# A change to a kernel

A Trainium2 kernel in raw Bass. Each change is traced through the code before it is run; then its result is given, and at the end why.

## The inputs

From the reference program:

~~~python
kernel_name = 'mk_lm_tower_d2_tok_ids768_r4_847d4d'
~~~

The reference program's inputs, by name, type and shape:

~~~text
x: int32 [64, 128]
itok_BS_0_255: int32 [64, 128]
mask_BS_i1_0: int32 [64, 128]
itok_BS_0_511: int32 [64, 128]
L0_tok_word_table: float32 [7500, 192]
L0_tok_demo_table: float32 [64, 192]
L0_tok_posi_table: float32 [128, 192]
L0_tok_seg_table: float32 [2, 192]
L0_tok_ln_gamma: float32 [192]
L0_tok_ln_beta: float32 [192]
L0_attn_Wqkv_w: float32 [576, 192]
L0_attn_Wqkv_b: float32 [576]
L0_attn_Wproj_w: float32 [192, 192]
L0_attn_Wproj_b: float32 [192]
L0_ffn_gate_w: float32 [192, 4]
L0_ffn_gate_b: float32 [4]
L0_ffn_gate_center: float32 [4]
L0_ffn_w1: float32 [4, 192, 768]
L0_ffn_b1: float32 [4, 768]
L0_ffn_w2: float32 [4, 768, 192]
L0_ffn_b2: float32 [4, 192]
L1_attn_W_in: float32 [768, 192]
L1_attn_conv_w: float32 [384, 4]
L1_attn_conv_b: float32 [384]
L1_attn_W_xproj: float32 [44, 384]
L1_attn_W_dt: float32 [384, 12]
L1_attn_b_dt: float32 [384]
L1_attn_A_log: float32 [384, 16]
L1_attn_D_param: float32 [384]
L1_attn_W_out: float32 [192, 384]
L1_ffn_router_w: float32 [192, 8]
L1_ffn_router_b: float32 [8]
L1_ffn_w1: float32 [8, 192, 768]
L1_ffn_b1: float32 [8, 768]
L1_ffn_w2: float32 [8, 768, 192]
L1_ffn_b2: float32 [8, 192]
~~~

## The kernel

This version passes the check below. Parts that the changes do not touch are left out, as marked.

~~~python
from contextlib import ExitStack
import concourse.bass as bass
from concourse import mybir
ALU = mybir.AluOpType
ACT = mybir.ActivationFunctionType
AX = mybir.AxisListType.X
F32 = mybir.dt.float32
BF16 = mybir.dt.bfloat16
I32 = mybir.dt.int32
U32 = mybir.dt.uint32
P = 128
B = 64
C = 192
CR = C - P
G = 4
NG = B // G
TOK = G * P
HEADS, HD = 12, 16
RG = 4
HC = HEADS // RG
# ... lines 21 to 29 left out
    def sem(self, name):
        self.sems.append(self.enter_context(self.nc.semaphore(name)))
        return self.sems[-1]
# ... lines 33 to 47 left out
class LayerNorm:
    def __init__(self, nc, ctx, name, eps, K):
        self.nc, self.eps, self.const, self.go = nc, eps, K.mhalf, K.go
        sb = lambda n, s: ctx.enter_context(nc.sbuf_tensor(f"{name}_{n}", s, F32))
        sem = lambda n: ctx.sem(f"{name}_{n}")
# ... lines 53 to 58 left out
    def stats(self, dve, g, src):
# ... lines 60 to 65 left out
    def rstd(self, pool, g):
        pool.wait_ge(self.mv_done, g * G + G)
        stand_alone(pool, self.go)
        pool.tensor_scalar(self.ve[:, :], self.mv[:, :, 1], self.eps, None, ALU.add).then_inc(self.eps_done, 1)
        pool.wait_ge(self.eps_done, g + 1)
        pool.tensor_tensor(self.rs[:, :], self.ve[:, :], self.const[:, 0:G], ALU.pow).then_inc(self.rs_done, 1)
    def normalise(self, dve, g, src, dst, done):
        dve.wait_ge(self.rs_done, g + 1)
        for j in range(G):
            dve.tensor_scalar(dst(j), src(j), self.mv[:, j, 0:1], self.rs[:, j:j + 1],
                              ALU.subtract, ALU.mult).then_inc(done, 1)
def constants(nc, ctx, A):
    sb = lambda n, s, dt=F32: ctx.enter_context(nc.sbuf_tensor(n, s, dt))
    sem = lambda n: ctx.sem(n)
    K = type("Constants", (), {})()
    K.ident = sb("ident", [P, P])
    K.identb = sb("identb", [P, P], BF16)
    K.mhalf = sb("mhalf", [P, G])
    K.ones = sb("ones", [P, P])
    K.go = sem("stand_alone")
    K.software = [sem(f"software_dma{b}") for b in range(12)]
    zeroed, made = sem("const_zeroed"), sem("const_made")
    with nc.Block() as block:
        @block.gpsimd
        def _(pool):
            pool.memset(K.ident[:, :], 0.0).then_inc(zeroed, 1)
# ... lines 92 to 99 left out
def attention_phase(nc, A, H, bank, K, X0, X1):
    with Phase(nc) as ctx:
        sb = lambda n, s, dt=F32: ctx.enter_context(nc.sbuf_tensor(n, s, dt))
        sem = lambda n: ctx.sem(n)
# ... lines 104 to 124 left out
        V = [sb(f"V{i}", [P, G, HEADS, 32]) for i in range(2)]
        qT = [sb(f"qT{i}", [P, HC, TOK]) for i in range(2)]
        NE = 4
        mx = sb("mx", [P, NE, HC])
        S = sb("S", [P, NE, HC, P])
        ST = sb("ST", [P, NE, HC, P])
        OT = sb("OT", [P, 2, HC, P])
# ... lines 132 to 150 left out
        OB = (5, 2)
# ... lines 152 to 204 left out
        with nc.Block() as block:
# ... lines 206 to 220 left out
            first = lambda g: isinstance(g, int) and g == 0
# ... lines 222 to 229 left out
            def _(sp):
# ... lines 231 to 233 left out
                for X, r, w in ((X0, R0, C + 1), (X1, R1, C + 1)):
                    rows = X.rearrange("(q p r) c -> q p r c", r=r, p=P)
                    for q in range(X.shape[0] // (P * r)):
                        sp.dma_start(rows[q, :, :, :], zeros[:, 0:r, 0:w]).then_inc(s_clr, 16)
# ... lines 238 to 241 left out
            def pool_front(pool, g):
# ... lines 243 to 252 left out
                pool.tensor_tensor(xn[:, :, :], xn[:, :, :], gam[:, :].unsqueeze(1).to_broadcast([P, G, C]),
                                   ALU.mult).then_inc(s_gam, 1)
# ... lines 255 to 257 left out
                pool.tensor_tensor(h1[:, :, :], xn[:, :, :], bet[:, :].unsqueeze(1).to_broadcast([P, G, C]),
                                   ALU.add).then_inc(s_h1, 1)
# ... lines 260 to 265 left out
            def dve_front(dve, g):
                later = not isinstance(g, int) or g > 0
                def onehots():
# ... lines 269 to 272 left out
                    dve.tensor_scalar(oh_d[:, :], did[:, :], col[0:66, 1:2], mul3[:, :], ALU.is_equal,
                                      ALU.mult).then_inc(s_onehot, 1)
                def embed():
                    dve.wait_ge(s_word, g * 64 + 64)
                    for b in range(2):
                        dve.wait_ge(s_embps, g * 2 + b + 1)
                        dve.tensor_tensor(emb[:, 2 * b:2 * b + 2, :],
                                          bank[:, 6 + b, 0:2 * C].rearrange("p (j c) -> p j c", j=2),
                                          word[:, 2 * b:2 * b + 2, :], ALU.add).then_inc(s_emb, 1)
# ... lines 282 to 294 left out
            def dve_unit(dve, g, u):
# ... lines 296 to 302 left out
                dve.tensor_tensor(S[:, u % NE, :, :], s_ps,
                                  mx[:, u % NE, :].unsqueeze(2).to_broadcast([P, HC, P]),
                                  ALU.subtract).then_inc(s_sub, 1)
            def dve_norm_att(dve, g, j):
# ... lines 307 to 313 left out
                dve.tensor_tensor(at[:, j % 2, :].rearrange("p (h d) -> p h d", h=HEADS), O[:, :, 0:HD],
                                  ri[:, j % 2, :].unsqueeze(2).to_broadcast([P, HEADS, HD]),
                                  ALU.mult).then_inc(s_at, 1)
            def dve_residual(dve, g, j):
# ... lines 318 to 322 left out
                dve.tensor_tensor(hs, hs, bank[:, OB[j % 2], 256:256 + C].unsqueeze(1), ALU.add).then_inc(s_out, 1)
# ... lines 324 to 338 left out
            def act_keep(act, g):
                act.wait_ge(s_h1, g + 1)
                act.copy(H[:, bass.ds(g * G, G), :], h1[:, :, :]).then_inc(s_h1kept, 1)
            def act_zT(act, g):
# ... lines 343 to 345 left out
                act.copy(zTa[:, :], bank[:, 6, :]).then_inc(s_zT, 1)
                act.wait_ge(s_zTps, g * 2 + 2)
                act.copy(zTb[0:CR, :], bank[0:CR, 7, :]).then_inc(s_zT, 1)
            def act_q(act, g, i, k):
                act.wait_ge(s_qps, g * 5 + k + 1)
                if k < HC:
                    act.copy(qT[i][:, k, :], bank[:, 6 + k % 2, :]).then_inc(s_q, 1)
# ... lines 353 to 356 left out
            def act_exp(act, g, u):
                act.wait_ge(s_sub, g * UN + u + 1)
                act.activation(S[:, u % NE, :, :], S[:, u % NE, :, :], ACT.Exp, scale=HD ** -0.5).then_inc(s_exp, 1)
            def act_pT(act, g, u):
                n = g * UN + u
                act.wait_ge(s_pT, n + 1)
                act.copy(ST[:, u % NE, :, :], bank[:, 3 + u % 2, 0:HC * P].rearrange("p (c k) -> p c k", c=HC)).then_inc(s_pTc, 1)
            def act_OT(act, g, j):
# ... lines 365 to 368 left out
                act.copy(OT[:, j % 2, :, :], bank[:, OB[j % 2], 0:HC * P].rearrange("p (c q) -> p c q", c=HC)).then_inc(s_OT, 1)
            def act_aT(act, g, j):
                n = g * G + j
                act.wait_ge(s_aT, n + 1)
                act.copy(aTa[:, j % 2, :], bank[:, OB[j % 2], 0:P]).then_inc(s_aTc, 1)
                act.copy(aTb[0:CR, j % 2, :], bank[0:CR, OB[j % 2], P:2 * P]).then_inc(s_aTc, 1)
# ... lines 375 to 398 left out
            def pe_embed(pe, g):
# ... lines 400 to 403 left out
                for b in range(2):
                    for j in (2 * b, 2 * b + 1):
# ... lines 406 to 408 left out
                        mm = pe.matmul(o, oh_d[:, sl], ds_t[:, :], start=False, stop=True)
                    mm.then_inc(s_embps, 1)
            def pe_zT(pe, g):
                pe.wait_ge(s_z, g * G + G)
                pe.wait_ge(s_emb, g * 2 + 2)
                for j in range(G):
                    mm = pe.transpose(bank[:, 6, j * P:(j + 1) * P], z[:, j, 0:P], K.ident[:, :])
                mm.then_inc(s_zTps, 1)
                for j in range(G):
                    mm = pe.transpose(bank[0:CR, 7, j * P:(j + 1) * P], z[:, j, P:C], K.ident[:, :])
                mm.then_inc(s_zTps, 1)
            def pe_q(pe, g, k):
# ... lines 421 to 428 left out
                else:
                    for j in (2 * (k - HC), 2 * (k - HC) + 1):
# ... lines 431 to 433 left out
                        mm = pe.matmul(o, zTb[:, sl], wq_b[:, :], start=False, stop=True)
                    mm.then_inc(s_qps, 1)
            def pe_scores(pe, g, u, i):
# ... lines 437 to 443 left out
                for c in range(HC):
                    q = qT[i][32 * r:32 * r + HD, c, j * P:(j + 1) * P]
                    mm = pe.matmul(bank[:, u % 2, c * P:(c + 1) * P], q, q, start=False, stop=(c == HC - 1))
                mm.then_inc(s_sc, 1)
            def pe_probsT(pe, g, u):
# ... lines 449 to 452 left out
                for c in range(HC):
                    mm = pe.transpose(bank[:, 3 + u % 2, c * P:(c + 1) * P], S[:, u % NE, c, :], K.ident[:, :])
                mm.then_inc(s_pT, 1)
            def pe_pv(pe, g, u, i):
# ... lines 457 to 463 left out
                for c in range(HC):
                    h = RG * c + r
                    mm = pe.matmul(bank[32 * r:32 * r + 32, OB[j % 2], c * P:(c + 1) * P], V[i][:, j, h, :], ST[:, u % NE, c, :],
                                   start=True, stop=True)
                if r == RG - 1:
                    mm.then_inc(s_pv, 1)
            def pe_O(pe, g, j):
                pe.wait_ge(s_OT, g * G + j + 1)
                for c in range(HC):
                    mm = pe.transpose(bank[:, OB[j % 2], c * P:(c + 1) * P], OT[:, j % 2, c, :], K.ident[:, :])
                mm.then_inc(s_O, 1)
            def pe_aT(pe, g, j):
                pe.wait_ge(s_at, g * G + j + 1)
                pe.transpose(bank[:, OB[j % 2], 0:P], at[:, j % 2, 0:P], K.ident[:, :])
                pe.transpose(bank[0:CR, OB[j % 2], P:2 * P], at[:, j % 2, P:C], K.ident[:, :]).then_inc(s_aT, 1)
# ... lines 479 to 484 left out
            def pe_body(pe, g, nxt, i, units):
                for u in units:
# ... lines 487 to 493 left out
                    if nxt is not None:
                        if u == 1:
                            pe_embed(pe, nxt)
                        elif u == 9:
                            pe_zT(pe, nxt)
# ... lines 499 to 502 left out
            def _(pe):
                pe_embed(pe, 0)
                pe_zT(pe, 0)
# ... lines 506 to 508 left out
def expert_tiles_of(E, top):
    return top * B * P // TOK + E - 1
def expert_phase(nc, name, A, H, bank, K, E, top, center, X, Y, out=None):
    NT = expert_tiles_of(E, top)
    NJ = B * P // TOK
    with Phase(nc) as ctx:
        sb = lambda n, s, dt=F32: ctx.enter_context(nc.sbuf_tensor(f"{name}_{n}", s, dt))
        sem = lambda n: ctx.sem(f"{name}_{n}")
# ... lines 517 to 529 left out
def router_pass(nc, name, A, H, bank, K, E, Z, L):
    with Phase(nc) as ctx:
        sb = lambda n, s, dt=F32: ctx.enter_context(nc.sbuf_tensor(f"{name}r_{n}", s, dt))
        sem = lambda n: ctx.sem(f"{name}r_{n}")
# ... lines 534 to 536 left out
        zTa, zTb = [sb(f"zTa{b}", [P, TOK]) for b in two], [sb(f"zTb{b}", [CR + 1, TOK]) for b in two]
        lgT = [sb(f"lgT{b}", [E, TOK]) for b in two]
        ln = [LayerNorm(nc, ctx, f"{name}_ln{b}", 1e-5, K) for b in two]
        loaded, ones = sem("loaded"), sem("ones")
# ... lines 541 to 549 left out
        with nc.Block() as block:
# ... lines 551 to 556 left out
            def _(pool):
                def body(i, first, last):
                    for b in two:
                        ln[b].rstd(pool, i)
                pairs(pool, body)
            @block.vector
            def _(dve):
                def rows(i, b):
                    return lambda j: H[:, bass.ds((i * 2 + b) * G + j, 1), :].rearrange("p a c -> p (a c)")
                def norm(i, b, first):
                    g = i * 2 + b
                    if not first:
                        dve.wait_ge(s_zTps, (g - 1) * 2)
                        dve.wait_ge(s_kept, g - 1)
                    ln[b].normalise(dve, i, rows(i, b), lambda j: z[b][:, j, :], s_z)
                def body(i, first, last):
                    ln[1].stats(dve, i, rows(i, 1))
                    norm(i, 0, first)
                    if not last:
                        ln[0].stats(dve, i + 1, rows(i + 1, 0))
                    norm(i, 1, first)
                for b in two:
                    dve.memset(zTb[b][CR:CR + 1, :], 1.0).then_inc(ones, 1)
                ln[0].stats(dve, 0, rows(0, 0))
                pairs(dve, body)
            @block.scalar
            def _(act):
                def zT(i, b, first):
                    g = i * 2 + b
                    act.wait_ge(s_z, g * G + G)
                    act.copy(Z[:, bass.ds(g * G, G), :], z[b][:, :, :]).then_inc(s_kept, 1)
                    if not first:
                        act.wait_ge(s_lT, g - 1)
                    act.wait_ge(s_zTps, g * 2 + 1)
                    act.copy(zTa[b][:, :], bank[:, 3 * b, :]).then_inc(s_zT, 1)
                    act.wait_ge(s_zTps, g * 2 + 2)
                    act.copy(zTb[b][0:CR, :], bank[0:CR, 3 * b + 1, :]).then_inc(s_zT, 1)
                def lT(i, b):
                    act.wait_ge(s_lT, i * 2 + b + 1)
                    act.copy(lgT[b][:, :], bank[0:E, 3 * b + 2, :]).then_inc(s_lTc, 1)
                def keep(i, b):
                    g = i * 2 + b
                    act.wait_ge(s_lg, g + 1)
                    act.copy(L[:, :, bass.ds(g * G, G)], bank[:, 3 * b + 2, 0:G * E].rearrange("p (j e) -> p e j", j=G)).then_inc(s_L, 1)
                def body(i, first, last):
                    zT(i, 0, first)
                    if not first:
                        lT(i - 1, 1)
                        keep(i - 1, 0)
                    zT(i, 1, first)
                    lT(i, 0)
                    if not first:
# ... lines 609 to 614 left out
            def _(pe):
                def transposes(i, b, first):
                    g = i * 2 + b
                    pe.wait_ge(s_z, g * G + G)
                    if not first:
                        pe.wait_ge(s_zT, (g - 1) * 2)
                    for j in range(G):
                        mm = pe.transpose(bank[:, 3 * b, j * P:(j + 1) * P], z[b][:, j, 0:P], K.ident[:, :])
                    mm.then_inc(s_zTps, 1)
                    for j in range(G):
                        mm = pe.transpose(bank[0:CR, 3 * b + 1, j * P:(j + 1) * P], z[b][:, j, P:C], K.ident[:, :])
                    mm.then_inc(s_zTps, 1)
                def logits(i, b, first):
                    g = i * 2 + b
                    pe.wait_ge(s_zT, g * 2 + 2)
                    if not first:
# ... lines 631 to 633 left out
                def back(i, b):
                    pe.wait_ge(s_lTc, i * 2 + b + 1)
                    stand_alone(pe, K.go)
                    for j in range(G):
                        mm = pe.transpose(bank[:, 3 * b + 2, j * E:(j + 1) * E], lgT[b][:, j * P:(j + 1) * P], K.ident[0:E, 0:E])
                    mm.then_inc(s_lg, 1)
                def body(i, first, last):
                    transposes(i, 1, first)
                    if not first:
                        back(i - 1, 1)
                    logits(i, 0, first)
# ... lines 645 to 647 left out
                    logits(i, 1, first)
                pe.wait_ge(loaded, 48)
                pe.wait_ge(ones, 2)
# ... lines 651 to 653 left out
def routing(nc, name, A, bank, K, E, top, center, NT, NJ, L, pos_i, wgt, ex_i):
    with Phase(nc) as ctx:
        sb = lambda n, s, dt=F32: ctx.enter_context(nc.sbuf_tensor(f"{name}q_{n}", s, dt))
        sem = lambda n: ctx.sem(f"{name}q_{n}")
# ... lines 658 to 678 left out
        with nc.Block() as block:
# ... lines 680 to 697 left out
            def _(pe):
# ... lines 699 to 702 left out
                pe.matmul(bank[:, 1, 0:E * B], K.ones[:, :], a, start=True, stop=True).then_inc(s_rank, 1)
            @block.vector
            def _(dve):
# ... lines 706 to 711 left out
                step(dve.tensor_scalar(prio[:, :], row[:, 0:E], -1.0, float(E), ALU.mult, ALU.add))
                step(dve.tensor_scalar(lim[:, :], row[:, 0:NJ], float(TOK), None, ALU.mult))
# ... lines 714 to 716 left out
                if center:
                    dve.wait_ge(s_cen, 16)
                    step(dve.tensor_tensor(L[:, :, :], L[:, :, :], cen[:, :].unsqueeze(2).to_broadcast([P, E, B]), ALU.subtract))
                for k in range(top):
# ... lines 721 to 724 left out
                    step(dve.tensor_tensor(tmp[:, :, :], tmp[:, :, :], pb, ALU.mult))
                    step(dve.reduce_max(pm[:, :], over_e(tmp[:, :, :]), AX))
                    step(dve.tensor_tensor(oh[:, k, :, :], pb, pm[:, :].unsqueeze(1).to_broadcast([P, E, B]), ALU.is_equal))
                    if k == 0 and top == 2:
                        step(dve.scalar_tensor_tensor(L[:, :, :], oh[:, 0, :, :], -1.0e30, L[:, :, :], ALU.mult, ALU.add))
                if top == 2:
                    step(dve.tensor_tensor(posf[:, :], m[:, 1, :], m[:, 0, :], ALU.subtract))
                    dve.sem_inc(s_dif, 1)
                    step(dve.tensor_tensor(Aall[:, :, :], oh[:, 0, :, :], oh[:, 1, :, :], ALU.add))
# ... lines 734 to 736 left out
                if top == 2:
                    dve.wait_ge(s_exp, 1)
                    step(dve.tensor_scalar(den[:, :], ew[:, :], 1.0, None, ALU.add))
                    step(dve.reciprocal(wgt[:, 0, :], den[:, :]))
                    step(dve.tensor_tensor(wgt[:, 1, :], ew[:, :], wgt[:, 0, :], ALU.mult))
# ... lines 742 to 744 left out
                step(dve.tensor_tensor_scan(flat(incl), flat(keep), flat(cnt), 0.0, ALU.mult, ALU.add))
                step(dve.tensor_tensor(flat(pos), bank[:, 0, 0:E * B], flat(incl), ALU.add))
                step(dve.tensor_tensor(flat(pos), flat(pos), flat(cnt), ALU.subtract))
# ... lines 748 to 751 left out
                step(dve.tensor_tensor_scan(tincl[:, :], one[:, :], tiles[:, :], 0.0, ALU.mult, ALU.add))
                step(dve.tensor_tensor(tbase[:, :], tincl[:, :], tiles[:, :], ALU.subtract))
                step(dve.scalar_tensor_tensor(pos[:, :, :], tbase[:, :].unsqueeze(2).to_broadcast([P, E, B]), float(TOK),
                                              pos[:, :, :], ALU.mult, ALU.add))
                for k in range(top):
                    step(dve.tensor_tensor(tmp[:, :, :], oh[:, k, :, :], pos[:, :, :], ALU.mult))
# ... lines 758 to 763 left out
def scatter_rows(nc, name, K, top, Z, pos_i, X):
    with Phase(nc) as ctx:
        sb = lambda n, s, dt=F32: ctx.enter_context(nc.sbuf_tensor(f"{name}s_{n}", s, dt))
        sem = lambda n: ctx.sem(f"{name}s_{n}")
# ... lines 768 to 793 left out
        with nc.Block() as block:
            @block.scalar
            def _(act):
                def pair(i):
                    for b in range(2):
# ... lines 799 to 801 left out
                        for t in st[b]:
                            act.copy(t[:, :, 0:C], Z[:, bass.ds(i * (2 * G) + b * G, G), :]).then_inc(s_st, 1)
# ... lines 804 to 819 left out
def expert_tiles(nc, name, A, bank, K, NT, ex_i, X, Y):
    with Phase(nc) as ctx:
        sb = lambda n, s, dt=F32: ctx.enter_context(nc.sbuf_tensor(f"{name}t_{n}", s, dt))
        sem = lambda n: ctx.sem(f"{name}t_{n}")
# ... lines 824 to 832 left out
        xTa, xTb = [sb(f"xTa{b}", [P, TOK]) for b in two], [sb(f"xTb{b}", [CR + 1, TOK]) for b in two]
        h = [sb(f"h{b}", [P, HK, TOK]) for b in two]
        s_w, s_x = ([sem(f"{n}{b}") for b in two] for n in ("w_in", "x_in"))
        s_yout = ctx.software(K, 2)
        s_ones, s_xTps, s_xT, s_h, s_gelu, s_yps, s_y = (
            sem(n) for n in ("ones", "xTps_ready", "xT_ready", "hidden_ready", "gelu_ready", "yps_ready", "y_ready"))
        Xv = X.rearrange("(s p j) c -> p s (j c)", p=P, j=G)
        Yv = None if homing else Y.rearrange("(s p j) c -> p s (j c)", p=P, j=G)
        W1, B1, W2, B2 = (A[f"{name}_{n}"] for n in ("w1", "b1", "w2", "b2"))
        YB = (5, 6)
# ... lines 843 to 853 left out
        with nc.Block() as block:
# ... lines 855 to 898 left out
            def _(dve):
# ... lines 900 to 907 left out
                def out(i, b):
# ... lines 909 to 911 left out
                    for j in range(G):
                        dve.wait_ge(s_yps, s * G + j + 1)
                        dve.tensor_tensor(y[b][:, j, :], bank[:, YB[j % 2], 0:C], b2[b][:, :], ALU.add).then_inc(s_y, 1)
# ... lines 915 to 943 left out
            def _(pe):
                def transposes(i, b):
# ... lines 946 to 949 left out
                    for j in range(G):
                        mm = pe.transpose(bank[:, 0, j * P:(j + 1) * P], x[b][:, j, 0:P], K.ident[:, :])
                    mm.then_inc(s_xTps, 1)
                    for j in range(G):
                        mm = pe.transpose(bank[0:CR, 1, j * P:(j + 1) * P], x[b][:, j, P:C], K.ident[:, :])
                    mm.then_inc(s_xTps, 1)
                def first(i, b):
# ... lines 957 to 966 left out
                def second(i, b):
                    s = i * 2 + b
                    pe.wait_ge(s_gelu, s * HK + HK)
                    for j in range(G):
                        if j >= 2 or not (isinstance(i, int) and i == 0 and b == 0):
                            pe.wait_ge(s_y, s * G + j - 1)
                        for m in range(HK):
                            mm = pe.matmul(bank[:, YB[j % 2], 0:C], h[b][:, m, j * P:(j + 1) * P], w2[b][:, m, :],
                                           start=(m == 0), stop=(m == HK - 1))
                        mm.then_inc(s_yps, 1)
                pe.wait_ge(s_ones, 2)
                transposes(0, 0)
                first(0, 0)
                transposes(0, 1)
                second(0, 0)
                with pe.Fori(1, NT // 2) as i:
                    first(i - 1, 1)
                    transposes(i, 0)
                    second(i - 1, 1)
                    first(i, 0)
                    transposes(i, 1)
                    second(i, 0)
                first(NT // 2 - 1, 1)
# ... lines 990 to 992 left out
                if NT % 2:
                    first(NT // 2, 0)
                    second(NT // 2, 0)
def combine(nc, name, H, top, wgt, Y, out):
    with Phase(nc) as ctx:
        sb = lambda n, s, dt=F32: ctx.enter_context(nc.sbuf_tensor(f"{name}c_{n}", s, dt))
        sem = lambda n: ctx.sem(f"{name}c_{n}")
# ... lines 1000 to 1003 left out
        rows = out.rearrange("(t p) c -> p t c", p=P)
        Yv = Y[0:top * B * P, :].rearrange("(t p k) c -> p t (k c)", p=P, k=top)
        with nc.Block() as block:
            @block.sync
            def _(sp):
                def load(g, b):
                    sp.dma_start(yg[b][:, :, :, :].rearrange("p j k c -> p j (k c)"), Yv[:, bass.ds(g * G, G), :]).then_inc(s_in[b], 16)
                def groups(i, more):
                    for b in range(2):
# ... lines 1013 to 1015 left out
                        sp.dma_start(rows[:, part, :], H[:, part, :]).then_inc(stored, 16)
# ... lines 1017 to 1025 left out
            def _(dve):
                def add(i, b):
                    g = i * 2 + b
                    dve.wait_ge(s_in[b], i * 16 + 16)
                    for k in range(top):
                        for j in range(G):
# ... lines 1032 to 1034 left out
                            dve.scalar_tensor_tensor(hs, yg[b][:, j, k, :], wgt[:, k, bass.ds(g * G + j, 1)], hs,
                                                     ALU.mult, ALU.add).then_inc(s_add, 1)
                for b in range(2):
                    add(0, b)
                with dve.Fori(1, NG // 2) as i:
                    for b in range(2):
                        add(i, b)
def mamba_phase(nc, A, H, bank, K, Y, BCd):
    with Phase(nc) as ctx:
        sb = lambda n, s, dt=F32: ctx.enter_context(nc.sbuf_tensor(f"m_{n}", s, dt))
        sem = lambda n: ctx.sem(f"m_{n}")
        two = range(2)
        DC, NS, TAPS, R = 3, 16, 4, 12
        NQ, QN = 8, 2
# ... lines 1049 to 1060 stand in the diff
        BY_POOL = (0, 5, 7, 9, 11, 12, 13, 15)
        pool_reads = lambda n: sum(k < n for k in BY_POOL)
        reads = lambda n: DC * (n - pool_reads(n))
        READS, POOL_READS = reads(NS), pool_reads(NS)
        of_q = lambda q: range(q * QN, (q + 1) * QN)
        FIRST_POOL = [min((n % QN for n in of_q(q) if n in BY_POOL), default=None) for q in range(NQ)]
        FIRST_DVE = [min((n % QN for n in of_q(q) if n not in BY_POOL), default=None) for q in range(NQ)]
# ... lines 1068 to 1076 left out
        zTa, low = sb("zTa", [P, TOK]), sb("low", [P, TOK])
        zTb = low[0:CR, :]
        xp = sb("xp", [P, DC, G, PW])
        z = sb("z", [P, G, C])
        xc = [sb(f"xc{d}", [P, DC, TOK]) for d in two]
        r = sb("r", [P, DC, TOK])
        ys = r
# ... lines 1084 to 1089 stand in the diff
        Cb = [sb(f"Cb{b}", [P, QN, TOK]) for b in range(RC)]
        NX, AHEAD, LAG = 8, 2, 3
        xh = [sb(f"xh{b}", [P, DC, TOK]) for b in range(NX)]
        ln = LayerNorm(nc, ctx, "m_ln", 1e-5, K)
        loaded, s_Ac = sem("loaded"), sem("A_ready")
        mrs, s_mrs = sb("mrs", [P, G]), sem("mean_rstd")
        s_got, s_added, s_z, s_zTps, s_zT = (sem(n) for n in ("rows_in", "rows_added", "z_ready", "zTps_ready", "zT_ready"))
# ... lines 1097 to 1104 stand in the diff
        s_gy, s_ops, s_out = sem("gated_ready"), sem("outps_ready"), sem("res_ready")
        def seqs(t):
            return t.rearrange("p (b t) -> p b t", b=G)
        def later(g, d=0):
            return not isinstance(g, int) or g > 0 or d > 0
        with nc.Block() as block:
            @block.vector
            def _(dve):
# ... lines 1113 to 1115 left out
                for c in range(DC):
                    for k in range(TAPS):
                        dve.tensor_scalar(dg[:, c, k, :], K.ident[:, :], cw[:, c, k:k + 1], None, ALU.mult)
                    dve.tensor_scalar(dgD[:, c, :], K.ident[:, :], Dp[:, c:c + 1], None, ALU.mult)
                dve.wait_ge(s_Ac, 1)
                dve.tensor_scalar(Ac[:, :, :], Ac[:, :, :], -1.0, None, ALU.mult)
# ... lines 1122 to 1139 left out
        def chain(g, d, norm=True, first=False):
# ... lines 1141 to 1144 left out
            def dve_rows(dve):
                hs = H[:, bass.ds(gl * G, G), :]
                dve.wait_ge(s_got, (gl + 1) * 16)
                dve.tensor_tensor(hs, hs, z[:, :, :], ALU.add).then_inc(s_added, 1)
            def dve_stats(dve):
                dve.wait_ge(s_added, gl + 1)
                stand_alone(dve, K.go)
                ln.stats(dve, gl, hh)
            def pool_rstd(pool):
                ln.rstd(pool, gl)
                pool.wait_ge(ln.rs_done, gl + 1)
                stand_alone(pool, K.go)
                pool.tensor_tensor(mrs[:, :], ln.mv[:, :, 0], ln.rs[:, :], ALU.mult).then_inc(s_mrs, 1)
                pool.wait_ge(s_mrs, gl * 2 + 1)
                stand_alone(pool, K.go)
                pool.tensor_scalar(mrs[:, :], mrs[:, :], -1.0, None, ALU.mult).then_inc(s_mrs, 1)
            def act_norm(act):
                act.wait_ge(s_mrs, gl * 2 + 2)
                for j in range(G):
                    act.activation(z[:, j, :], hh(j), ACT.Identity, bias=mrs[:, j:j + 1], scale=ln.rs[:, j:j + 1]).then_inc(s_z, 1)
            def pe_zT(pe, i):
# ... lines 1166 to 1172 stand in the diff
                for j in range(G):
                    o, v = (bank[:, NB, j * P:(j + 1) * P], z[:, j, 0:P]) if i == 0 else (bank[0:CR, NB, j * P:(j + 1) * P], z[:, j, P:C])
                    mm = pe.transpose(o, v, K.ident[:, :])
                mm.then_inc(s_zTps, 1)
            def act_zT(act, i):
                if i == 0 and not first:
                    act.wait_ge(s_zps, gl * DC)
                act.wait_ge(s_zTps, gl * 2 + 1 + i)
                if i == 0:
                    act.copy(zTa[:, :], bank[:, NB, :]).then_inc(s_zT, 1)
                else:
                    act.copy(zTb, bank[0:CR, NB, :]).then_inc(s_zT, 1)
            def pe_x(pe, c):
# ... lines 1186 to 1190 left out
                pe.matmul(bank[:, NB, :], win_a[:, m], zTa[:, :], start=True, stop=False)
                pe.matmul(bank[:, NB, :], win_b[:, m], zTb, start=False, stop=True).then_inc(s_xps, 1)
            def act_x(act, c):
# ... lines 1194 to 1196 left out
                act.copy(xp[:, c, :, TAPS - 1:TAPS - 1 + P], seqs(bank[:, NB, :])).then_inc(s_xp, 1)
            def pe_gate(pe, c):
# ... lines 1199 to 1203 left out
                pe.matmul(bank[:, NB, :], win_a[:, m], zTa[:, :], start=True, stop=False)
                pe.matmul(bank[:, NB, :], win_b[:, m], zTb, start=False, stop=True).then_inc(s_zps, 1)
            def act_gate(act, c):
                act.wait_ge(s_zps, g * DC + c + 1)
                if c == 0 and deep:
                    act.wait_ge(s_gy, g * DC)
                act.copy(gz[:, c, :], bank[:, NB, :]).then_inc(s_zc, 1)
            def pe_conv(pe, c):
                if c:
                    pe.wait_ge(s_cv, s * DC + c)
# ... lines 1214 to 1220 stand in the diff
                mm.then_inc(s_cvps, 1)
# ... lines 1222 to 1228 stand in the diff
                act.wait_ge(s_cv, s * DC + DC)
                act.activation(xc[d][:, :, :], xc[d][:, :, :], ACT.Silu).then_inc(s_xc, 1)
                if d == 1:
                    act.wait_ge(s_zc, g * DC + DC)
                    act.activation(gz[:, :, :], gz[:, :, :], ACT.Silu).then_inc(s_gz, 1)
                act.preload_act_table_set("natural_log_exp_and_others")
            def pe_proj(pe):
# ... lines 1236 to 1240 left out
                for c in range(DC):
                    mm = pe.matmul(bank[PB:PB + PJ, NB, :], wx[:, c, :], xc[d][:, c, :], start=(c == 0), stop=(c == DC - 1))
                mm.then_inc(s_pjps, 1)
            def act_pj(act):
                act.wait_ge(s_pjps, s + 1)
                if not first:
                    act.wait_ge(s_dtps, s * DC)
                    act.wait_ge(s_BCw, s * 16)
                act.copy(low[PB:PB + PJ, :], bank[PB:PB + PJ, NB, :]).then_inc(s_pj, 1)
            def pe_dt(pe, c):
                if c == 0:
                    pe.wait_ge(s_pj, s + 1)
                else:
                    pe.wait_ge(s_abs, s * 2 * DC + 2 * c)
                pe.matmul(bank[:, NB, :], wdt[:, c * P:(c + 1) * P], low[PD:PD + R, :], start=True, stop=True).then_inc(s_dtps, 1)
# ... lines 1256 to 1262 stand in the diff
                        act.wait_ge(s_ops, g * 2)
                act.activation(e[d][:, c, :], bank[:, NB, :], ACT.Abs, bias=bdt[:, c:c + 1]).then_inc(s_abs, 1)
                act.activation(r[:, c, :], bank[:, NB, :], ACT.Relu, bias=bdt[:, c:c + 1]).then_inc(s_abs, 1)
            def act_e(act):
                act.wait_ge(s_abs, (s + 1) * 2 * DC)
                act.activation(e[d][:, :, :], e[d][:, :, :], ACT.Exp, scale=-1.0).then_inc(s_e, 1)
            def act_w1(act):
                act.wait_ge(s_e, s + 1)
                if deep:
                    act.wait_ge(s_dBx, (s - 1) * NS)
# ... lines 1273 to 1293 stand in the diff
            if norm and (d == 1 or first):
                at = (lambda p: p - 100) if first else (lambda p: p)
                put("dve", at(POS["rows"]), dve_rows)
                put("dve", at(POS["stats"]), dve_stats)
                put("pool", at(POS["rstd"]), pool_rstd)
                put("act", at(POS["norm"]), act_norm)
                for i in two:
                    put("pe", at(POS["pe_zT"][i]), pe_zT, i)
                    put("act", at(POS["act_zT"][i]), act_zT, i)
            stages = [("x", pe_x, act_x), ("gate", pe_gate, act_gate), ("conv", pe_conv, act_conv), ("dt", pe_dt, act_abs)]
            for name, on_pe, on_act in stages:
                if name == "x" and d == 1 or name == "gate" and d == 0:
                    continue
                for c in range(DC):
# ... lines 1308 to 1317 stand in the diff
        def at_step(g, d, n):
            if n >= NS:
                return (g, 1, n - NS) if d == 0 else (g + 1, 0, n - NS)
            if n < 0:
                return (g, 0, n + NS) if d == 1 else (g - 1, 1, n + NS)
            return g, d, n
        def pe_D(pe, g, d, c):
# ... lines 1325 to 1327 left out
            pe.matmul(bank[:, c, :], dgD[:, c, :], xc[d][:, c, :], start=(d == 0), stop=False).then_inc(s_D, 1)
        def pe_sum(pe, g, d, n, c):
# ... lines 1330 to 1333 left out
            mm = pe.matmul(bank[:, c, :], K.ident[:, :], xh[n % NX][:, c, :], start=False, stop=(d == 1 and n == NS - 1))
            mm.then_inc(s_red, 1)
        def pe_out(pe, g, i):
# ... lines 1337 to 1342 left out
            for j in (2 * i, 2 * i + 1):
                for c in range(DC):
                    mm = pe.matmul(bank[:, NB, (j % 2) * C:(j % 2 + 1) * C], ys[:, c, j * P:(j + 1) * P],
                                   wo[:, c, :], start=(c == 0), stop=(c == DC - 1))
            mm.then_inc(s_ops, 1)
        def act_decay(act, g, d, p):
            U = (g * 2 + d) * UNITS + p
            n, c = divmod(p, DC)
# ... lines 1351 to 1357 stand in the diff
                act.copy(o[:, :, edge:edge + 1], none[:, :].unsqueeze(2))
            act.activation(o[:, :, lo:hi], seqs(dt[d][:, c, :])[:, :, lo:hi], ACT.Exp, scale=Ac[:, c, n:n + 1]).then_inc(s_dA, 1)
        def dve_scan(dve, g, d, p):
            N, U = (g * 2 + d) * NS + p // DC, (g * 2 + d) * UNITS + p
            n, c = divmod(p, DC)
            dve.wait_ge(s_dA, U + 1)
# ... lines 1364 to 1372 left out
            dve.tensor_tensor_scan(o, bank[:, 3 + p % 3, way], xh[n % NX][:, c, way], 0.0, ALU.mult, ALU.add).then_inc(s_h, 1)
        def dve_read(dve, g, d, p):
# ... lines 1375 to 1380 left out
            dve.tensor_tensor(xh[n % NX][:, c, :], bank[:, 6, :], Cb[q % RC][:, n % QN, :], ALU.mult).then_inc(s_prv, 1)
        def pool_read(pool, g, d, n):
            s = g * 2 + d
            q = n // QN
            if n % QN == FIRST_POOL[q]:
                pool.wait_ge(s_C[q % RC], (s * (NQ // RC) + q // RC + 1) * 16)
            pool.wait_ge(s_h, s * UNITS + n * DC + DC)
            v = xh[n % NX][:, :, :]
            pool.tensor_tensor(v, v, Cb[q % RC][:, n % QN, :].unsqueeze(1).to_broadcast([P, DC, TOK]), ALU.mult).then_inc(s_prp, 1)
        def pool_dBx(pool, g, d, n):
# ... lines 1391 to 1397 stand in the diff
                pool.wait_ge(s_red, (s * NS + n - NX + 1) * DC)
            pool.tensor_tensor(xh[n % NX][:, :, :], u[d][:, :, :], Bb[q % RB][:, n % QN, :].unsqueeze(1).to_broadcast([P, DC, TOK]),
                               ALU.mult).then_inc(s_dBx, 1)
        def dve_y(dve, g, c):
            dve.wait_ge(s_red, (g * 2 * NS + 2 * NS - 1) * DC + c + 1)
            if c == 0:
                dve.wait_ge(s_gz, g + 1)
            dve.tensor_tensor(ys[:, c, :], bank[:, c, :], gz[:, c, :], ALU.mult).then_inc(s_gy, 1)
        def dve_out(dve, g, i):
            dve.wait_ge(s_ops, g * 2 + i + 1)
            hs = H[:, bass.ds(g * G + 2 * i, 2), :]
            dve.scalar_tensor_tensor(hs, bank[:, NB, 0:2 * C].rearrange("p (j c) -> p j c", j=2), 0.5, hs,
                                     ALU.mult, ALU.add).then_inc(s_out, 1)
        def sp_rows(sp, g):
            if later(g):
                sp.wait_ge(s_zTps, g * 2)
            rows = Y[0:B * P, :].rearrange("(t p) c -> p t c", p=P)
            sp.dma_start(z[:, :, :], rows[:, bass.ds(g * G, G), :]).then_inc(s_got, 16)
# ... lines 1416 to 1419 left out
        def sp_in(sp, t, done, lo, d, q):
            rows = BCd[d, lo + q * QN:lo + (q + 1) * QN, :].rearrange("n t -> (n t)")
            sp.dma_start(t[q % len(t)][:, :, :].rearrange("p n t -> p (n t)"), rows.partition_broadcast(P)).then_inc(done[q % len(t)], 16)
# ... lines 1423 to 1437 left out
        def sums_at(carry):
            plan, done = [], -LAG * DC
            for p in range(UNITS):
                upto = p + 1 - LAG * DC
                begun = sum(p >= at for at in POS["pe_D0"])
# ... lines 1443 to 1462 left out
        def program(eng, name, main, before, after):
            for _, f, a in in_order(chain(0, 0, first=True)[name]):
                f(eng, *a)
            before(eng)
            def group(g, last):
                slot(eng, name, g, 0, chain(g, 1, norm=not last)[name], main, last)
# ... lines 1469 to 1474 left out
        with nc.Block() as block:
            @block.tensor
            def _(pe):
                def main(pe, g, d, p, end):
                    carry = d == 0 and later(g)
                    if carry and p in POS["pe_D0"]:
                        pe_D(pe, g, d, POS["pe_D0"].index(p))
                    elif not carry and p in POS["pe_D1"]:
                        pe_D(pe, g, d, POS["pe_D1"].index(p))
# ... lines 1484 to 1486 left out
                    if carry and p in POS["pe_out"]:
                        pe_out(pe, g - 1, POS["pe_out"].index(p))
# ... lines 1489 to 1516 left out
            def _(dve):
                def main(dve, g, d, p, end):
# ... lines 1519 to 1521 left out
                    if d == 0 and later(g):
                        if p in POS["y"]:
                            dve_y(dve, g - 1, POS["y"].index(p))
                        elif p in POS["out"]:
                            dve_out(dve, g - 1, POS["out"].index(p))
# ... lines 1527 to 1564 left out
def tower(nc, A, out, upto=4):
    with Phase(nc) as ctx:
        H = ctx.enter_context(nc.sbuf_tensor("H", [P, B, C], F32))
        bank = ctx.enter_context(nc.psum_tensor("bank", [P, 8, 512], F32))
        K = constants(nc, ctx, A)
        n0, n1 = expert_tiles_of(E0, 1) * TOK, expert_tiles_of(E1, 2) * TOK
        X0 = nc.dram_tensor("slots_x0", (n0, C + 1), F32).ap()
        Y0 = nc.dram_tensor("rows_y0", (2 * B * P + SPARE, C), F32).ap()
        BCd = nc.dram_tensor("BC_rows", (2, 32, TOK), F32).ap()
# ... lines 1574 to 1620 left out
~~~

## The check

Each version is built for the chip and then run in the instruction-level simulator with its race detector on. The run must end, and the outputs must be finite and agree with the reference within bounds. A version can fail by a data race, a semaphore race, a deadlock, NaN or inf, wrong values, a read of memory that it has not written, or a refusal by the build. The simulator fills memory that was never written with NaN and refuses most reads of bytes that still belong to an earlier tile.

## Change 1, to the kernel above

~~~diff
--- before.py
+++ after.py
@@ -1049,12 +1049,13 @@
         UNITS = NS * DC
         POS = {
             "y": (7, 8, 10), "pe_D0": (9, 10, 13), "pe_D1": (0, 6, 9), "pe_out": (18, 19), "out": (19, 22),
-            "rows": 17, "stats": 18, "rstd": 23, "norm": 25, "pe_zT": (29, 32),
-            "act_zT": (38, 47), "pe_x0": (2, 4, 9), "act_x0": (4, 7, 8), "pe_conv0": (12, 13, 15), "act_conv0": (12, 14, 19),
+            "rows": 17, "stats": 18, "rstd": 23, "norm": 25, "pe_zT": (43, 45),
+            "act_zT": (45, 47), "pe_x0": (2, 4, 9), "act_x0": (4, 7, 8), "pe_conv0": (12, 13, 15), "act_conv0": (12, 14, 19),
             "pe_conv1": (0, 3, 8), "act_conv1": (0, 6, 10), "pe_gate1": (10, 11, 15), "act_gate1": (11, 13, 18), "pe_dt0": (23, 24, 26),
             "act_dt0": (26, 28, 29), "pe_dt1": (22, 24, 25), "act_dt1": (27, 30, 31), "pe_pj": (21, 21), "act_pj": (25, 25),
-            "act_xc": (21, 20), "act_e": (32, 32), "act_w1": (32, 34), "er": (32, 35), "act_ln": (37, 38),
-            "corr": (36, 38), "dt": (37, 39), "u": (39, 40),
+            "act_xc": (21, 20), "act_e": (32, 32), "act_w1": (32, 34), "act_ln": (37, 38),
+            "pe_sp0": (38, 40, 42), "act_sp0": (39, 41, 43), "u0": (39, 41, 43),
+            "pe_sp1": (38, 40, 42), "act_sp1": (39, 41, 43), "u1": (39, 41, 43),
         }
         PB, PD, PJ = 64, 96, 44
         NB = 7
@@ -1084,6 +1085,7 @@
         dt = [sb(f"dt{d}", [P, DC, TOK]) for d in two]
         u = [sb(f"u{d}", [P, DC, TOK]) for d in two]
         e, w1 = dt, u
+        lw = sb("lw", [P, DC, TOK])
         gz = sb("gz", [P, DC, TOK])
         RB, RC = 4, 2
         Bb = [sb(f"Bb{b}", [P, QN, TOK]) for b in range(RB)]
@@ -1097,8 +1099,8 @@
         s_xps, s_xp, s_zps, s_zc, s_gz = (sem(n) for n in ("xps_ready", "xp_ready", "zps_ready", "z_copied", "gate_ready"))
         s_cvps, s_cv, s_xc, s_pjps, s_pj = (sem(n) for n in ("convps_ready", "conv_ready", "xc_ready", "pjps_ready", "pj_ready"))
         s_BCw, s_B, s_C = sem("BC_written"), [sem(f"B_in{b}") for b in range(RB)], [sem(f"C_in{b}") for b in range(RC)]
-        s_dtps, s_abs, s_e, s_w1, s_ln, s_nc, s_sp, s_er = (
-            sem(n) for n in ("dtps_ready", "abs_ready", "e_ready", "e1_ready", "ln_ready", "corr_ready", "dt_ready", "r_plus_e_ready"))
+        s_dtps, s_abs, s_e, s_w1, s_ln, s_nc, s_sp, s_spps = (
+            sem(n) for n in ("dtps_ready", "abs_ready", "e_ready", "e1_ready", "ln_ready", "one_minus_w1_ready", "dt_ready", "softplus_ready"))
         s_u, s_D = sem("u_ready"), sem("D_added")
         s_dA, s_dBx, s_h, s_prv, s_prp, s_red = (
             sem(n) for n in ("dA_ready", "dBx_ready", "h_ready", "read_by_dve", "read_by_pool", "summed"))
@@ -1166,7 +1168,7 @@
                 if i == 0:
                     pe.wait_ge(s_z, gl * G + G)
                     if not first:
-                        pe.wait_ge(s_abs, (s + 1) * 2 * DC)
+                        pe.wait_ge(s_u, (s + 1) * DC)
                 else:
                     pe.wait_ge(s_zT, gl * 2 + 1)
                 stand_alone(pe, K.go)
@@ -1214,7 +1216,7 @@
                 elif d == 0:
                     pe.wait_ge(s_xp, g * DC + DC)
                 else:
-                    pe.wait_ge(s_abs, s * 2 * DC)
+                    pe.wait_ge(s_u, s * DC)
                 for k in range(TAPS):
                     o = k if d == 0 else 2 * (TAPS - 1) - k
                     mm = pe.matmul(bank[:, NB, :], dg[:, c, k, :], xp[:, c, :, o:o + P], start=(k == 0), stop=(k == TAPS - 1))
@@ -1222,7 +1224,7 @@
             def act_conv(act, c):
                 act.wait_ge(s_cvps, s * DC + c + 1)
                 if c == 0 and deep:
-                    act.wait_ge(s_u, s - 1)
+                    act.wait_ge(s_u, (s - 1) * DC)
                     act.wait_ge(s_D, (s - 1) * DC)
                 act.activation(xc[d][:, c, :], bank[:, NB, :], ACT.Identity, bias=cb[:, c:c + 1]).then_inc(s_cv, 1)
             def act_xc(act):
@@ -1256,7 +1258,7 @@
             def act_abs(act, c):
                 act.wait_ge(s_dtps, s * DC + c + 1)
                 if c == 0 and not first:
-                    act.wait_ge(s_sp, s)
+                    act.wait_ge(s_spps, s * DC)
                     if deep:
                         act.wait_ge(s_dA, (s - 1) * UNITS)
                     if d == 1 and deep:
@@ -1273,21 +1275,25 @@
                 act.activation(w1[d][:, :, :], e[d][:, :, :], ACT.Identity, bias=K.ones[:, 0:1]).then_inc(s_w1, 1)
             def act_ln(act):
                 act.wait_ge(s_w1, s + 1)
-                act.wait_ge(s_er, s + 1)
-                act.activation(dt[d][:, :, :], w1[d][:, :, :], ACT.Ln).then_inc(s_ln, 1)
-            def pool_er(pool):
-                pool.wait_ge(s_e, s + 1)
-                pool.tensor_tensor(r[:, :, :], r[:, :, :], e[d][:, :, :], ALU.add).then_inc(s_er, 1)
-            def dve_corr(dve):
-                dve.wait_ge(s_ln, s + 1)
-                dve.scalar_tensor_tensor(w1[d][:, :, :], w1[d][:, :, :], -1.0, dt[d][:, :, :], ALU.add, ALU.subtract).then_inc(s_nc, 1)
-            def dve_dt(dve):
-                dve.wait_ge(s_nc, s + 1)
-                dve.wait_ge(s_er, s + 1)
-                dve.tensor_tensor(dt[d][:, :, :], r[:, :, :], w1[d][:, :, :], ALU.subtract).then_inc(s_sp, 1)
-            def dve_u(dve):
-                dve.wait_ge(s_sp, s + 1)
-                dve.tensor_tensor(u[d][:, :, :], dt[d][:, :, :], xc[d][:, :, :], ALU.mult).then_inc(s_u, 1)
+                if not first:
+                    act.wait_ge(s_spps, s * DC)
+                act.activation(lw[:, :, :], w1[d][:, :, :], ACT.Ln).then_inc(s_ln, 1)
+                act.wait_ge(s_ln, s + 1)
+                act.activation(w1[d][:, :, :], w1[d][:, :, :], ACT.Identity, bias=K.ones[:, 0:1], scale=-1.0).then_inc(s_nc, 1)
+            def pe_sp(pe, c):
+                if c == 0:
+                    pe.wait_ge(s_nc, s + 1)
+                else:
+                    pe.wait_ge(s_u, s * DC + c)
+                for k, t in enumerate((r, e[d], w1[d], lw)):
+                    mm = pe.matmul(bank[:, NB, :], K.ident[:, :], t[:, c, :], start=(k == 0), stop=(k == 3))
+                mm.then_inc(s_spps, 1)
+            def act_sp(act, c):
+                act.wait_ge(s_spps, s * DC + c + 1)
+                act.copy(dt[d][:, c, :], bank[:, NB, :]).then_inc(s_sp, 1)
+            def dve_u(dve, c):
+                dve.wait_ge(s_sp, s * DC + c + 1)
+                dve.tensor_tensor(u[d][:, c, :], bank[:, NB, :], xc[d][:, c, :], ALU.mult).then_inc(s_u, 1)
             W = {"pe": [], "act": [], "dve": [], "pool": []}
             def put(eng, at, f, *a):
                 W[eng].append((at, f, a))
@@ -1308,10 +1314,10 @@
                     put("pe", POS[f"pe_{name}{d}"][c], on_pe, c)
                     put("act", POS[f"act_{name}{d}"][c], on_act, c)
             put("pe", POS["pe_pj"][d], pe_proj)
-            put("dve", POS["corr"][d], dve_corr)
-            put("dve", POS["dt"][d], dve_dt)
-            put("dve", POS["u"][d], dve_u)
-            put("pool", POS["er"][d], pool_er)
+            for c in range(DC):
+                put("pe", POS[f"pe_sp{d}"][c], pe_sp, c)
+                put("act", POS[f"act_sp{d}"][c], act_sp, c)
+                put("dve", POS[f"u{d}"][c], dve_u, c)
             for name, f in (("xc", act_xc), ("pj", act_pj), ("e", act_e), ("w1", act_w1), ("ln", act_ln)):
                 put("act", POS["act_" + name][d], f)
             return W
@@ -1351,7 +1357,7 @@
             lo, hi, edge = (1, P, 0) if d == 0 else (0, P - 1, P - 1)
             o = seqs(bank[:, 3 + p % 3, :])
             if p == 0:
-                act.wait_ge(s_sp, g * 2 + d + 1)
+                act.wait_ge(s_sp, (g * 2 + d + 1) * DC)
             if later(g, d) or p >= 3:
                 act.wait_ge(s_h, U - 2)
             if p < 3:
@@ -1391,7 +1397,7 @@
             s = g * 2 + d
             q = n // QN
             if n == 0:
-                pool.wait_ge(s_u, s + 1)
+                pool.wait_ge(s_u, (s + 1) * DC)
             if n % QN == 0:
                 pool.wait_ge(s_B[q % RB], (s * (NQ // RB) + q // RB + 1) * 16)
             if later(g, d) or n >= NX:
~~~

### Trace

1. Hunks in order.
 - POS: `pe_zT` (29,32)→(43,45), `act_zT` (38,47)→(45,47). "er", "corr", "dt", "u" go. `pe_sp`, `act_sp` and `u0`/`u1` come in at 38..43.
 - New SBUF buffer `lw` [P, 3, 512] F32.
 - Semaphore `s_er` goes and `s_spps` comes, so the count is unchanged. `s_sp` and `s_u` now rise 3 per slot.
 - `pe_zT` and `pe_conv` (d=1): the wait moves from `s_abs` to `s_u`.
 - `act_conv`: `s_u` is rescaled. `act_abs`: `s_sp` becomes `s_spps`.
 - `act_ln` writes `lw`, then rewrites `w1`. The Pool and DVE correction steps are replaced by `pe_sp`, `act_sp`, `dve_u(c)` through bank 7.
 - `put` calls follow. `act_decay` and `pool_dBx` waits are rescaled.

2. Space. `lw` adds 3*512*4 = 6144 B per partition.
 - Printed large buffers: H 49152, xh 49152, Bb 16384, Cb 8192, xc/dt/u 36864, r/gz/lw 18432, zTa+low 4096, z 3072. Subtotal 185344.
 - xp with PW = 134 (inferred from offsets up to 2*(TAPS-1)) is 6432, giving 191776. Constants 512+256+16+512 = 1296, giving 193072.
 - Weight shapes inferred from use: win_a and win_b 3072 each (wdt lies in the same tensor as win_b), wx 528, wo 2304, dg 6144, dgD 1536, Ac 192, together 16848. Total 209920.
 - Small tiles (cw, Dp, cb, bdt, mrs, none, LayerNorm) are about 300, giving roughly 210200.
 - The Trainium skill's SBUF page gives 224 KiB less 16 KiB of descriptor scratch, about 208 KiB. About 2.6 KB remains. The declarations at 1068 to 1076 are left out, so this is an estimate that fits, with some risk.

3. Arithmetic. Old: corr = (w1-1) - ln w1, and dt = (r+e) - corr = r+e+1-w1+ln w1. New: `Identity` with `scale=-1.0` and bias 1 gives 1-w1, and the four identity matmuls add r, e, 1-w1, lw. The expression is the same. `start=(k == 0)` overwrites the bank and the rest accumulate over the same 512 columns of one bank. Operands are fp32, as in `pe_sum`. Values agree to rounding.

4. Aliases: `e, w1 = dt, u`. In `act_ln`, Ln reads `w1[d]` into `lw`, then `act.wait_ge(s_ln, s + 1)` stands before the in-place rewrite, so the read has finished. Does `pe_sp` see all four operands? It waits for `s_nc` s+1. Before that ACT waited for `s_abs` (in act_e), `s_e` (act_w1), `s_w1` and `s_ln`. So r, e, w1 and lw have all landed.

5. Does `act_sp(c)` overwrite e too early? It writes `dt[d][:, c, :]` after `s_spps` s*3+c+1, when the matmuls on column c are complete; `pe_sp(c+1)` reads another c. `dve_u(c)` overwrites `w1[d][:, c, :]` after `s_sp` s*3+c+1, which follows the same matmuls. Closed by these two waits.

6. Bank 7 inside the chain, s=0.
 - pe_sp(0) waits `s_nc` 1, which follows all Abs/Relu reads.
 - act_sp(0) waits spps 1 and gives sp 1; dve_u(0) waits sp 1, reads the bank after ACT has finished, and gives u 1.
 - pe_sp(1) waits `s_u` 1; pe_sp(2) waits 2. For s=5 the values are 16 and 17. ACT and DVE never read the bank together, and PE writes after both.
 - `dve_u` has one PSUM and one SBUF input, which is legal.

7. Bank 7 across stages. `pe_zT(0)` at 43 follows pe_sp(2) at 42 and waits `s_u` (s+1)*3: the final reader is done. `pe_conv` d=1, c=0 waits `s_u` s*3, the end of the previous chain, which is 3 after the first chain. For `pe_x`, the previous user is act_zT(1); its wait is in left-out lines, but the last bank user before it is unchanged. After the final group, dve_y follows dve_u on DVE.

8. Buffer r and its alias `ys`. Removed waits: `s_er` in act_ln and dve_dt, `s_e` in pool_er, `s_ln` in corr, `s_nc` in dt. Pool no longer writes r. The next act_abs waits `s_spps` s*3, so PE has read r. Does dve_y at step 7 write `ys` while PE still reads r? DVE already passed dve_u(2)'s wait on `s_sp`, which stands behind `s_spps` of every column. The overwrite after pe_out is held by `s_ops` g*2, still present.

9. `lw` reuse: `if not first: act.wait_ge(s_spps, s * DC)` covers the former slot's reads, and PE reads it only after this slot's write. The next write to `w1[d]` (slot s+2) keeps its `s_dBx` wait for Pool. For `e[d]`, `s_dA` (s-1)*UNITS covers the decays. `xc[d]` reuse: `s_u` (s-1)*3 means slots 0..s-2 are fully multiplied.

10. Consumers: act_decay p=0 waits `s_sp` (s+1)*3, all three copies. pool_dBx n=0 waits `s_u` (s+1)*3. Both match three increments per slot from one engine each.

11. Deadlock at the new positions.
 - PE 38 waits for act_ln at 37 or 38. ACT 38 needs scans up to 35 and DVE needs decays up to there; Pool's n=12..14 need sums through n=6. At p=36 sums reach unit 27, so they are past.
 - 38→39→39→40→41→41→42→43→43 rises monotonically.
 - pe_zT(0) at 43 needs dve_u at 43, which needs ACT 43, which needs PE 42. pe_zT(1) at 45 needs act_zT(0) at 45, which needs PE 43. act_zT(1) at 47 needs PE 45. No cycle.
 - Pool with AHEAD 2 asks for the next slot's u near n=14 (p=42). DVE up to 43 needs only dBx 14, issued earlier. PE at 42 sums up to unit 33 (n=11), whose Pool read comes earlier. The Pool schedule is left out, but no printed line closes a loop.

12. `sp_rows` waits `s_zTps` g*2, and the transposes of a group now come 13 steps later. The rows for g+1 are consumed at step 17 of slot (g,0), while the transposes of g end at step 45 of slot (g-1,0), a whole slot earlier. Where SP queues this wait among the B/C loads is left out, a residual risk. z itself is protected: act_norm follows s_added, and the reload follows the transposes.

13. zTa/zTb: act_zT(0) waits `s_zps` gl*3, after the gates at 10..15. Later positions only relax this. `low` rows from 64 up are disjoint from zTb rows 0..63. In the first chain, the at() shift keeps zT before x, and sp (38+) after ln (37).

14. Weighing: no printed line yields a fault. The riskiest new access is DVE's write of `u[d][:, c, :]` over `w1` while PE works; `dve.wait_ge(s_sp, s * DC + c + 1)` closes it. Residual risks are the tight SBUF total and the unseen SP order. The forecast is that the version should pass.

Verdict before the run: it passes the check (chance of passing: 80 in 100).

### Result

The version passed the check.

## Why change 1 passed

A near version deadlocked:

~~~text
DeadlockException: Deadlock detected!
simulate(): machine quiescent with 7 timeline(s) still parked — deadlock:
  Core 0: ACT waits for PE, PE waits for DVE, DVE waits for ACT.
  The program has branches, so an instruction said to be still to come may never run.
  Core 0: ACT is stuck at I-6476 (TensorCopy, kernel.py:1184): m_zTps_ready (Sem210) is 2 and must be >= 3. PE I-5324 (Matmult, kernel.py:1177) would add 1, but comes 4 instructions after I-5320, where PE is stuck; 3 more instructions would add to it.
[cut]
~~~

From that version to this one:

~~~diff
--- before.py
+++ after.py
@@ -1050,6 +1050,6 @@
         POS = {
             "y": (7, 8, 10), "pe_D0": (9, 10, 13), "pe_D1": (0, 6, 9), "pe_out": (18, 19), "out": (19, 22),
-            "rows": 17, "stats": 18, "rstd": 23, "norm": 25, "pe_zT": (29, 32),
-            "act_zT": (38, 47), "pe_x0": (2, 4, 9), "act_x0": (4, 7, 8), "pe_conv0": (12, 13, 15), "act_conv0": (12, 14, 19),
+            "rows": 17, "stats": 18, "rstd": 23, "norm": 25, "pe_zT": (43, 45),
+            "act_zT": (45, 47), "pe_x0": (2, 4, 9), "act_x0": (4, 7, 8), "pe_conv0": (12, 13, 15), "act_conv0": (12, 14, 19),
             "pe_conv1": (0, 3, 8), "act_conv1": (0, 6, 10), "pe_gate1": (10, 11, 15), "act_gate1": (11, 13, 18), "pe_dt0": (23, 24, 26),
             "act_dt0": (26, 28, 29), "pe_dt1": (22, 24, 25), "act_dt1": (27, 30, 31), "pe_pj": (21, 21), "act_pj": (25, 25),
~~~

The easiest place to break was PE queue order. The change makes `pe_zT(0)` wait for `pe.wait_ge(s_u, (s + 1) * DC)`, the last `dve_u` of the same chain. That `dve_u` needs `act_sp`, which needs `pe_sp` on the same PE queue. So the code requires `pe_zT` after `pe_sp` (38, 40, 42) and `act_zT` after `act_sp` (39, 41, 43). `"pe_zT": (43, 45)` and `"act_zT": (45, 47)` give that order.

The near version kept `"pe_zT": (29, 32)` and `"act_zT": (38, 47)`. In the first group's d=1 chain (s=1, gl=1), PE reaches `pe_zT(0)` at 29 and needs `s_u` 6, while `pe_sp` at 38 stands behind it. ACT stops in `act_zT(0)` at 38, needing gl*2+1 = 3. This is the message's "m_zTps_ready (Sem210) is 2 and must be >= 3", with PE stuck at I-5320, before I-5324 that would add 1. I-5320 is likely that `s_u` wait. The message does not print DVE's wait; it is likely on `s_dA` or `s_sp`, since ACT issues nothing past its stop.

The old positions were sound with the old wait on `s_abs`, whose Abs and Relu come by position 31 on ACT.

The trace in hindsight. The forecast was right. Step 11 decided it: "pe_zT(0) at 43 needs dve_u at 43, which needs ACT 43, which needs PE 42" is the dependency that the near version turned into a cycle. Step 12 is false in "now come 13 steps later": 29 to 43 is 14 steps, and only 32 to 45 is 13. Its conclusion is unaffected. Step 14 names the `u` over `w1` write as the riskiest access; the near run points to the `pe_zT` placement. Steps 2, 7, 11 and 12 rested partly on left-out declarations, waits and schedules. The pass settles the doubts about SBUF space and SP order for the build and the simulator; a chip run is not run.

To carry over. When a wait in a software-pipelined schedule is moved to a later event, find which queues must produce that event, and check that each producer stands ahead of the waiter in its own in-order queue, including the partner engine's matching step.
